# Rescheduling of the step plan: feature turns, FFN weight preparation, the first batch's projections and the ending, with finer waits in the down projection

A Trainium2 kernel in raw Bass, reviewed for correctness before it was run.

## The reference

~~~python
import numpy as np
import jax
import jax.numpy as jnp
def _softmax(x, axis=-1):
    return jax.nn.softmax(x, axis=axis)
def _gelu(x):
    return jax.nn.gelu(x, approximate=True)
def _silu(x):
    return jax.nn.silu(x)
def _sigmoid(x):
    return jax.nn.sigmoid(x)
def _layernorm(x, axis=-1, eps=1e-05):
    m = jnp.mean(x, axis=axis, keepdims=True)
    v = jnp.var(x, axis=axis, keepdims=True)
    return (x - m) / jnp.sqrt(v + eps)
def _scatter_add(tgt, idx, src, axis=0):
    return tgt.at[idx].add(src)
def _segment_sum(src, seg, n):
    return jax.ops.segment_sum(src, seg, n)
kernel_name = 'mk_seq_postln_d1_jaxref_r4_934021'
def setup_inputs(seed: int=0):
    np.random.seed(seed)
    _w = jnp.asarray
    def _L0_attn_setup():
        import jax, jax.numpy as jnp
        import numpy as np
        B, T, D_MODEL = (2, 256, 256)
        H, DEPTH = (8, 5)
        DH = D_MODEL // H
        key = jax.random.key(seed)
        k_x, k_wp, k_bp, k_wv, k_wo = jax.random.split(key, 5)
        x = jax.random.normal(k_x, (B, T, D_MODEL), dtype=jnp.float32)
        Wp = jax.random.normal(k_wp, (D_MODEL, H * DEPTH), dtype=jnp.float32) * 0.02
        bp = jnp.zeros((H * DEPTH,), dtype=jnp.float32)
        Wv = jax.random.normal(k_wv, (D_MODEL, D_MODEL), dtype=jnp.float32) * 0.02
        Wo = jax.random.normal(k_wo, (D_MODEL, D_MODEL), dtype=jnp.float32) * 0.02
        return {'x': x, 'Wp': Wp, 'bp': bp, 'Wv': Wv, 'Wo': Wo}
    _L0_attn_in = _L0_attn_setup()
    def _L0_ffn_setup():
        import jax, jax.numpy as jnp
        import numpy as np
        DIM = 256
        HIDDEN = 768
        SCALE = 1.0 / 127.0
        def _dequant(w_int, dtype):
            return w_int.astype(dtype) * jnp.asarray(SCALE, dtype)
        key = jax.random.key(seed)
        k_x, k_g, k_u, k_d = jax.random.split(key, 4)
        x = jax.random.normal(k_x, (4, 512, DIM), dtype=jnp.float32)
        w_gate = jax.random.randint(k_g, (HIDDEN, DIM), -127, 128, dtype=jnp.int32)
        w_up = jax.random.randint(k_u, (HIDDEN, DIM), -127, 128, dtype=jnp.int32)
        w_down = jax.random.randint(k_d, (DIM, HIDDEN), -127, 128, dtype=jnp.int32)
        return {'x': x, 'w_gate': w_gate, 'w_up': w_up, 'w_down': w_down}
    _L0_ffn_in = _L0_ffn_setup()
    _d = {'L0_attn_x': _L0_attn_in['x'], 'L0_attn_Wp': _L0_attn_in['Wp'], 'L0_attn_bp': _L0_attn_in['bp'], 'L0_attn_Wv': _L0_attn_in['Wv'], 'L0_attn_Wo': _L0_attn_in['Wo'], 'L0_ffn_w_gate': _L0_ffn_in['w_gate'], 'L0_ffn_w_up': _L0_ffn_in['w_up'], 'L0_ffn_w_down': _L0_ffn_in['w_down']}
    _x0 = _d['L0_attn_x']
    _d['L0_attn_x'] = jax.random.normal(jax.random.fold_in(jax.random.key(seed), 1), (8, 1024, 256), dtype=_x0.dtype)
    del _x0
    return _d
def reference(L0_attn_x, L0_attn_Wp, L0_attn_bp, L0_attn_Wv, L0_attn_Wo, L0_ffn_w_gate, L0_ffn_w_up, L0_ffn_w_down):
    def _L0_attn_ref(x, Wp, bp, Wv, Wo):
        import jax, jax.numpy as jnp
        import numpy as np
        B, T, D_MODEL = (2, 256, 256)
        H, DEPTH = (8, 5)
        DH = D_MODEL // H
        Bx, Tx, d = x.shape
        paths = jax.nn.sigmoid(x @ Wp + bp)
        paths = paths.reshape(Bx, Tx, H, DEPTH).transpose(0, 2, 1, 3)
        pq = paths[:, :, :, None, :]
        pk = paths[:, :, None, :, :]
        agree = pq * pk + (1.0 - pq) * (1.0 - pk)
        sim = jnp.cumprod(agree, axis=-1).sum(axis=-1) / DEPTH
        mask = jnp.triu(jnp.ones((Tx, Tx), dtype=bool), k=1)
        sim = jnp.where(mask[None, None], -jnp.inf, sim)
        attn = jax.nn.softmax(sim, axis=-1)
        V = (x @ Wv).reshape(Bx, Tx, H, DH).transpose(0, 2, 1, 3)
        ctx = jnp.einsum('bhqk,bhkd->bhqd', attn, V)
        ctx = ctx.transpose(0, 2, 1, 3).reshape(Bx, Tx, d)
        return ctx @ Wo
    def _L0_ffn_ref(x, w_gate, w_up, w_down):
        import jax, jax.numpy as jnp
        import numpy as np
        DIM = 256
        HIDDEN = 768
        SCALE = 1.0 / 127.0
        def _dequant(w_int, dtype):
            return w_int.astype(dtype) * jnp.asarray(SCALE, dtype)
        wg = _dequant(w_gate, x.dtype)
        wu = _dequant(w_up, x.dtype)
        wd = _dequant(w_down, x.dtype)
        gate = jnp.einsum('bsd,hd->bsh', x, wg)
        up = jnp.einsum('bsd,hd->bsh', x, wu)
        h = jax.nn.silu(gate) * up
        return jnp.einsum('bsh,dh->bsd', h, wd)
    x = L0_attn_x
    x = _layernorm(x + _L0_attn_ref(x, L0_attn_Wp, L0_attn_bp, L0_attn_Wv, L0_attn_Wo), axis=-1)
    x = _layernorm(x + _L0_ffn_ref(x, L0_ffn_w_gate, L0_ffn_w_up, L0_ffn_w_down), axis=-1)
    return x
_drawn_inputs = setup_inputs
def setup_inputs(seed=0):
    import zlib
    import numpy as np
    out = dict(_drawn_inputs(seed))
    spreads = {'L0_attn_bp': (0.0, 0.8)}
    factors = {'L0_attn_Wp': 8.0, 'L0_attn_Wv': 4.439, 'L0_attn_Wo': 4.431}
    for name, (base, spread) in spreads.items():
        noise = np.random.default_rng([zlib.crc32(name.encode()), seed]).standard_normal(out[name].shape)
        drawn = base * np.exp(spread * noise) if base else spread * noise
        out[name] = jnp.asarray(drawn.astype(out[name].dtype))
    for name, factor in factors.items():
        out[name] = (out[name] * factor).astype(out[name].dtype)
    return out
~~~

## The kernel before

This version passed the check below.

Parts that the change does not touch are left out, as marked.

~~~python
from contextlib import ExitStack
import concourse.bass as bass
from concourse import mybir
P = 128
ALU = mybir.AluOpType
ACT = mybir.ActivationFunctionType
AX = mybir.AxisListType
F32 = mybir.dt.float32
F16 = mybir.dt.float16
BF16 = mybir.dt.bfloat16
I32 = mybir.dt.int32
RMAX = bass.bass_isa.ReduceOp.max
DEPTH = 5
NF = 2 ** DEPTH
QUANT = 1.0 / 127.0
EPS = 1e-5
CH = 512
P_SLOTS = 3
HSLOTS = 3
LAG = 2
def seq_postln_kernel(nc, x, xT, Wp, bp, Wv, Wo, wgT, wuT, wdT, out):
    B, T, D = x.shape
    H = Wp.shape[1] // DEPTH
    DH = D // H
    F = wgT.shape[1]
    NT = T // P
    KD = D // P
    NG = H // 4
    NC = T // CH
    TC = CH // P
    M1 = F // P
    HD = H * DEPTH
    HT = NT // 2
    VZ = D + HD
    assert DH == 32 and NF == 32 and KD == 2 and NG == 2 and NC == 2 and M1 == 6 and NT == 8
    CHUNKS = [(c, g) for c in range(NC) for g in range(NG)]
    STEPS = [(q, c, g, j) for q, (c, g) in enumerate(CHUNKS) for j in range(TC * (c + 1))]
    NS = len(STEPS)
    NQ = len(CHUNKS)
    DIAG = [i for i, (q, c, g, j) in enumerate(STEPS) if j >= TC * c]
    LAST = {q: max(i for i, s in enumerate(STEPS) if s[0] == q) for q in range(NQ)}
    GROUP_END = {g: max(i for i, s in enumerate(STEPS) if s[2] == g) + 1 for g in range(NG)}
    GATES = NC * M1
    STACK_DMAS = 4 * 2
    SPLIT_AT = (0, 1, 9, 12)
    def gate_pair(d, n):
        return [("gate", d, n), ("tanh", d, n), ("up", d, n), ("hidden", d, n)]
    def halves(d, n):
        return [("hid_hi", d, n), ("hid_lo", d, n)]
    def turn_x1(d, c):
        return [(kind, d, c, k) for k in range(KD) for kind in ("turn_x1", "split_x1")]
    def turn_f(d, g, c):
        return [("turn_f", d, g, c), ("phi", d, g, c)]
    def vz(d, *tiles):
        return [(kind, d, t) for t in tiles for kind in ("vz", "vz_out")]
    def project(d, c):
        return [(kind, d, c, s) for s in range(2) for kind in ("project", "residual")]
    def down(d, c, s):
        return [("down", d, c, s), ("ffn_residual", d, c, s)]
    def norm(ln, d, c):
        return [("stats", ln, d, c), ("rsqrt", ln, d, c)]
    BETWEEN = {
        0: [("stack", 0, 1)] + down(-1, 0, 0),
        1: down(-1, 0, 1) + norm(1, -1, 0),
        2: vz(1, 0, 1, 2) + [("apply", 1, -1, 0), ("store", -1, 0)],
        3: project(-1, 1) + norm(0, -1, 1),
        4: vz(1, 3, 4, 5) + [("load_x", 0), ("apply", 0, -1, 1), ("bias", 1, 0), ("squash", 1, 0)],
        5: vz(1, 6, 7) + [("features", 1, 0)],
        6: turn_x1(-1, 1) + [("load_xT", 2), ("bias", 1, 1), ("squash", 1, 1)]
            + turn_f(1, 0, 0) + turn_f(1, 1, 0) + [("features", 1, 1)],
        7: gate_pair(-1, 6),
        8: gate_pair(-1, 7) + halves(-1, 6) + turn_f(1, 0, 1) + [("phi_store", 1, 0)],
        9: gate_pair(-1, 8) + halves(-1, 7) + turn_f(1, 1, 1) + [("phi_store", 1, 1)],
        10: gate_pair(-1, 9) + halves(-1, 8),
        11: project(0, 0) + halves(-1, 9) + norm(0, 0, 0),
        12: gate_pair(-1, 10) + [("apply", 0, 0, 0)],
        13: gate_pair(-1, 11) + halves(-1, 10),
        14: turn_x1(0, 0) + halves(-1, 11),
        15: down(-1, 1, 0),
        16: [("stack", 1, 0)] + down(-1, 1, 1) + norm(1, -1, 1),
        17: gate_pair(0, 0) + [("apply", 1, -1, 1), ("store", -1, 1)],
        18: gate_pair(0, 1) + halves(0, 0),
        19: gate_pair(0, 2) + halves(0, 1),
        20: gate_pair(0, 3) + halves(0, 2),
        21: gate_pair(0, 4) + halves(0, 3),
        22: gate_pair(0, 5) + halves(0, 4),
        23: halves(0, 5),
    }
    BATCH_AT = {"stats": 2, "rsqrt": 2, "apply": 2}
    LAST_BETWEEN = {
        17: gate_pair(0, 0) + [("apply", 1, -1, 1), ("store", -1, 1)],
        18: halves(0, 0),
        19: gate_pair(0, 1),
        20: halves(0, 1),
        21: gate_pair(0, 2),
        22: halves(0, 2),
        23: [],
    }
    def ending():
        b = B - 1
        return ([("weigh", b, NS - 3)] + gate_pair(b, 3) + [("weigh", b, NS - 2), ("weigh", b, NS - 1)] + halves(b, 3)
                + [("normalise", b, NQ - 1)] + gate_pair(b, 4) + halves(b, 4) + gate_pair(b, 5) + halves(b, 5)
                + project(b, 1) + norm(0, b, 1) + down(b, 0, 0) + [("apply", 0, b, 1)]
                + turn_x1(b, 1) + down(b, 0, 1)
                + gate_pair(b, 6) + gate_pair(b, 7) + halves(b, 6) + gate_pair(b, 8) + halves(b, 7)
                + norm(1, b, 0) + gate_pair(b, 9) + halves(b, 8) + [("apply", 1, b, 0), ("store", b, 0)]
                + gate_pair(b, 10) + halves(b, 9) + gate_pair(b, 11) + halves(b, 10) + halves(b, 11)
                + [step for s in range(2) for step in down(b, 1, s)
                   + [("stats_half", b, 1, s), ("apply_half", b, 1, s), ("store_half", b, 1, s)]])
    def between(b, i):
        found = []
        for what, *n in (LAST_BETWEEN if b == B - 1 and i in LAST_BETWEEN else FIRST_BETWEEN if b == 0 and i in FIRST_BETWEEN else BETWEEN)[i]:
            at = BATCH_AT.get(what, 1) - 1
            n[at] += b
            if 0 <= n[at] < B and (what not in ("load_x", "load_xT", "stack") or n[at] > 0):
                found += [(what, *n)]
        return found
    def first_projections():
        def paths(c):
            return [("paths", 0, c), ("bias", 0, c), ("squash", 0, c), ("features", 0, c)]
        return ([("scale",)] + paths(0) + vz(0, 0) + turn_f(0, 0, 0) + [("phi_store", 0, 0, 0), ("stack", 0, 0, 0)]
                + turn_f(0, 1, 0) + paths(1) + vz(0, 1) + [("phi_store", 0, 1, 0), ("stack", 0, 1, 0)]
                + turn_f(0, 0, 1) + turn_f(0, 1, 1) + vz(0, 2, 3)
                + [("phi_store", 0, 0, 1), ("phi_store", 0, 1, 1), ("stack", 0, 0, 1), ("stack", 0, 1, 1), ("load_rest",)])
    FIRST_BETWEEN = {
        0: vz(0, 4), 1: vz(0, 5), 2: vz(0, 6), 3: vz(0, 7) + [("load_xT", 1)], 4: [], 5: [],
        6: vz(1, 0, 1, 2),
        7: vz(1, 3, 4, 5) + [("bias", 1, 0), ("squash", 1, 0)],
        8: vz(1, 6, 7) + [("load_xT", 2), ("features", 1, 0), ("bias", 1, 1), ("squash", 1, 1)],
        9: [("features", 1, 1)],
        10: turn_f(1, 0, 0) + turn_f(1, 1, 0),
        13: turn_f(1, 0, 1) + [("phi_store", 1, 0)],
        14: turn_f(1, 1, 1) + turn_x1(0, 0) + [("phi_store", 1, 1)],
    }
    def attention(s):
        b, i = divmod(s, NS)
        plan = []
        if b < B:
            plan += [("scores", b, i), ("exps", b, i)]
            if i in DIAG:
                plan += [("mask", b, i)]
            if s in SPLIT_AT:
                plan += [("weights", SPLIT_AT.index(s))]
        plan += between(b, i)
        if LAG <= s < B * NS - 1:
            b, i = divmod(s - LAG, NS)
            plan += [("weigh", b, i)] + [("normalise", b, q) for q in range(NQ) if LAST[q] == i]
        return plan
    PLAN = first_projections()
    for s in range(B * NS):
        PLAN += attention(s)
    ENDING = len(PLAN)
    PLAN += ending()
    FIRST_GATE = min(n for n, e in enumerate(PLAN) if e[0] == "gate")
    MISC, misc_uses, turn = {}, [0] * 6, 0
    for at, (what, *n) in enumerate(PLAN):
        if what in ("paths", "scale", "vz", "turn_f", "project", "turn_x1", "gate", "up", "down"):
            k = turn % (2 if at < ENDING else 6)
            MISC[(what, *n)] = (k, misc_uses[k])
            misc_uses[k] += 1
            turn += 1
    TURNS = {tuple(n): at for at, n in enumerate([n for what, *n in PLAN if what == "turn_f"])}
    NORM = {tuple(n): at for at, n in enumerate([n for what, *n in PLAN if what == "stats"])}
    with ExitStack() as ctx:
        def sb(name, shape, dt):
            return ctx.enter_context(nc.sbuf_tensor(name, shape, dt))
        def sem(name):
            return ctx.enter_context(nc.semaphore(name))
        xT_sb = sb("xT_sb", [P, KD, T], F32)
        x_sb = sb("x_sb", [P, NT, D], F32)
        vz_sb = sb("vz_sb", [P, 2, NT, VZ], F32)
        z_sb = sb("z_sb", [P, NT, HD], F32)
        u_sb = sb("u_sb", [P, NT * H, DEPTH], F32)
        feat = sb("feat", [P, NT * H, NF], F32)
        phi_hi = sb("phi_hi", [P, NG, T], F16)
        phi_lo = sb("phi_lo", [P, NG, T], F16)
# ... lines 177 to 187 left out
        WN = KD * F
        HB = M1 * CH // 2
        work = sb("work", [P, 2 * HB + (2 + 2 + HSLOTS) * CH], F32)
        hid_hi = work[:, 0:HB].bitcast(F16).rearrange("p (m n) -> p m n", m=M1)
        hid_lo = work[:, HB:2 * HB].bitcast(F16).rearrange("p (m n) -> p m n", m=M1)
        tanh_g = work[:, 2 * HB:2 * HB + 2 * CH].rearrange("p (s n) -> p s n", s=2)
        gated = work[:, 2 * HB + 2 * CH:2 * HB + 4 * CH].rearrange("p (s n) -> p s n", s=2)
# ... lines 195 to 219 left out
        slot = [ctx.enter_context(nc.psum_tensor(f"slot{n}", [P, 2, CH], F32)) for n in range(2)]
        ctx_ps = ctx.enter_context(nc.psum_tensor("ctx_ps", [P, CH], F32))
        den_ps = ctx.enter_context(nc.psum_tensor("den_ps", [P, CH], F32))
        misc = [ctx.enter_context(nc.psum_tensor(f"misc{n}", [P, CH], F32)) for n in range(2)]
# ... lines 224 to 264 left out
        hid_hi_ready = sem("hid_hi_ready")
        hid_lo_ready = sem("hid_lo_ready")
        split_step = sem("split_step")
        w_max_ready = sem("w_max_ready")
# ... lines 269 to 271 left out
        phi_dram = nc.dram_tensor("phi_dram", (2, H * NF, T), F16, kind="Internal").ap()
# ... lines 273 to 277 left out
        def _(sp):
            def load_xT(b):
                k, n = MISC["vz", b - 1, NT - 1]
                sp.wait_ge(misc_filled[k], n + 1)
                sp.dma_start(xT_sb[:, :, :], xT_v[b, :, :, :]).then_inc(xT_in, 16)
            def load_x(b):
                k, n = MISC["project", b - 1, 1, 1]
                sp.wait_ge(misc_drained[k], n + 1)
                sp.dma_start(x_sb[:, :, :], x_v[b, :, :, :]).then_inc(x_in, 16)
            def phi_store(b, g, c=None):
                for half in range(NC) if c is None else (c,):
                    k, n = MISC["turn_f", b, g, half]
                    sp.wait_ge(misc_drained[k], n + 1)
                if b == 1:
                    for half in range(NC):
                        sp.wait_ge(first_stacks_in[g][half], 16 * STACK_DMAS)
                elif b >= 2:
                    sp.wait_ge(stacks_in[g], 16 * STACK_DMAS * (b - 1))
                cols = slice(0, T) if c is None else slice(CH * c, CH * (c + 1))
                done = phi_stored[g] if c is None else first_phi_stored[g][c]
                for r, part in enumerate((phi_hi, phi_lo)):
                    sp.dma_start(phi_dram[r, g * P:(g + 1) * P, cols], part[:, g, cols]).then_inc(done, 16)
            def stack(b, g, c=None):
                if b >= 1:
                    sp.wait_ge(slot_filled[1], NS * (b - 1) + GROUP_END[g])
                if c is None:
                    sp.wait_ge(phi_stored[g], 16 * 2 * b)
                else:
                    sp.wait_ge(first_phi_stored[g][c], 16 * 2)
                done = stacks_in[g] if c is None else first_stacks_in[g][c]
                cols = slice(0, T) if c is None else slice(CH * c, CH * (c + 1))
                for q in range(4):
                    for dest, r in ((key_stack, q // 2), (query_stack, q % 2)):
                        sp.dma_start(dest[32 * q:32 * q + 32, 4 * g:4 * g + 4, cols],
                                     phi_dram[r, g * P:(g + 1) * P, cols].rearrange("(h p) n -> p h n", p=NF))\
                            .then_inc(done, 16)
            def store_half(b, c, s):
                sp.wait_ge(ln_done, TC * len(NORM) + 2 * (s + 1))
                tiles = slice(TC * c + 2 * s, TC * c + 2 * s + 2)
                sp.dma_start(out_v[b, :, tiles, :], x1[:, tiles, :]).then_inc(out_stored[c], 16)
            def store(b, c):
                sp.wait_ge(ln_done, TC * (NORM[1, b, c] + 1))
                sp.dma_start(out_v[b, :, TC * c:TC * (c + 1), :],
# ... lines 321 to 326 left out
            for n, w in enumerate((wgT, wuT)):
                sp.dma_start(w_int[n].rearrange("p (k n) -> p k n", k=KD),
                             w.rearrange("(k p) n -> p k n", p=P)).then_inc(ints_in, 16)
            def load_rest():
                sp.dma_start(w_int[2].rearrange("p (m n) -> p m n", m=M1),
                             wdT.rearrange("(m p) n -> p m n", p=P)).then_inc(wd_in, 16)
                sp.dma_start(wo_sb[:, :, :], Wo.rearrange("(k p) n -> p k n", p=P)).then_inc(wo_in, 16)
                sp.dma_start(x_sb[:, :, :], x_v[0, :, :, :]).then_inc(x_in, 16)
            for what, *n in PLAN:
                if what == "load_xT":
                    load_xT(*n)
                elif what == "load_x":
                    load_x(*n)
                elif what == "phi_store":
                    phi_store(*n)
                elif what == "stack":
                    stack(*n)
                elif what == "load_rest":
                    load_rest()
                elif what == "store":
                    store(*n)
                elif what == "store_half":
                    store_half(*n)
            for c in range(NC):
                sp.wait_ge(out_stored[c], 16 * (B + (c == NC - 1)))
        @block.gpsimd
        def _(pool):
            pool.memset(ident[:, :], 0.0).then_inc(ident_ready, 1)
            pool.memset(neg_half[:, :], -0.5).then_inc(consts_ready, 1)
            pool.memset(ones[:, :], 1.0).then_inc(consts_ready, 1)
            pool.wait_ge(ident_ready, 1)
            pool.affine_select(out=ident[:, :], in_=ident[:, :], compare_op=ALU.not_equal, fill=1.0,
                               base=0, pattern=[[-1, P]], channel_multiplier=1).then_inc(ident_ready, 1)
            def mask(b, i):
                q, c, g, j = STEPS[i]
                off = P * j - CH * c
                s = NS * b + i
                for p in range(2):
                    pool.wait_ge(slot_drained[p], s + 1)
                tile = probs[:, s % P_SLOTS, :, off:off + P]
                pool.affine_select(out=tile, in_=tile, compare_op=ALU.is_ge, fill=0.0, base=0,
                                   pattern=[[0, 4], [1, P]], channel_multiplier=-1).then_inc(masked, 1)
            def rsqrt(ln, b, c):
                pool.wait_ge(var_ready, NORM[ln, b, c] + 1)
                pool.tensor_tensor(rstd[:, :], var_eps[:, :], neg_half[:, :], ALU.pow).then_inc(rstd_ready, 1)
            def rsqrt_half(b, c, s):
                pool.wait_ge(var_ready, len(NORM) + s + 1)
                cols = slice(2 * s, 2 * s + 2)
                pool.tensor_tensor(rstd[:, cols], var_eps[:, cols], neg_half[:, cols], ALU.pow).then_inc(rstd_ready, 1)
            def hidden_lo(b, n):
                pool.wait_ge(hid_hi_ready, GATES * b + n + 1)
                pool.tensor_tensor(hid_lo[:, n % M1, :], hid[:, n % HSLOTS, :],
                                   hid_hi[:, n % M1, :], ALU.subtract).then_inc(hid_lo_ready, 1)
            for what, *n in PLAN:
                if what == "mask":
                    mask(*n)
                elif what == "rsqrt":
                    rsqrt(*n)
                elif what == "stats_half":
                    rsqrt_half(*n)
                elif what == "hid_lo":
                    hidden_lo(*n)
                elif what == "weights" and n[0] == 2:
                    pool.wait_ge(w_max_ready, 4)
                    pool.partition_all_reduce(w_gmax[:, :], w_max[:, :], P, RMAX).then_inc(w_gmax_ready, 1)
        @block.scalar
        def _(act):
            def vz_out(b, t):
                k, n = MISC["vz", b, t]
                act.wait_ge(misc_filled[k], n + 1)
                cols = D if b == 0 else VZ
                act.activation(vz_sb[:, b % 2, t, 0:cols], misc[k][:, 0:cols], ACT.Copy).then_inc(misc_drained[k], 1)
            def squash(b, h):
                act.wait_ge(z_ready, 2 * b + h + 1)
                act.activation(u_sb[:, HT * H * h:HT * H * (h + 1), :].rearrange("p a d -> p (a d)"),
                               z_sb[:, HT * h:HT * (h + 1), :].rearrange("p t n -> p (t n)"),
                               ACT.Tanh, scale=0.5).then_inc(u_ready, 1)
            def phi_high(b, g, c):
                k, n = MISC["turn_f", b, g, c]
                act.wait_ge(misc_filled[k], n + 1)
                if b == 0 and g == 0 and c == 0:
                    act.wait_ge(scale_ready, 1)
                if b >= 1 and c == 0:
                    if b == 1:
                        for half in range(NC):
                            act.wait_ge(first_phi_stored[g][half], 16 * 2)
                    else:
                        act.wait_ge(phi_stored[g], 16 * 2 * (b - 1))
                act.activation(phi_hi[:, g, CH * c:CH * (c + 1)], misc[k][:, :], ACT.Copy,
                               scale=feat_scale[:, 0:1]).then_inc(phi_hi_ready, 1)
            def exps(b, i):
                q, c, g, j = STEPS[i]
                off = max(P * j - CH * c, 0)
                s = NS * b + i
                if s >= P_SLOTS:
                    act.wait_ge(pv_done, s - P_SLOTS + 1)
# ... lines 423 to 426 left out
            def x1_high(b, c, k2):
                k, n = MISC["turn_x1", b, c, k2]
                act.wait_ge(misc_filled[k], n + 1)
                act.activation(x1T_hi[:, k2, CH * c:CH * (c + 1)], misc[k][:, :],
                               ACT.Copy).then_inc(x1T_hi_ready, 1)
            def gate_tanh(b, n):
                k, u = MISC["gate", b, n]
                act.wait_ge(misc_filled[k], u + 1)
                act.activation(tanh_g[:, n % 2, :], misc[k][:, :], ACT.Tanh,
                               scale=0.5 * QUANT).then_inc(tanh_ready, 1)
            def hidden_hi(b, n):
                k, u = MISC["up", b, n]
                act.wait_ge(misc_drained[k], u + 1)
                act.activation(hid_hi[:, n % M1, :], hid[:, n % HSLOTS, :], ACT.Copy).then_inc(hid_hi_ready, 1)
            for what, *n in PLAN:
                if what == "vz_out":
                    vz_out(*n)
                elif what == "squash":
                    squash(*n)
                elif what == "phi":
                    phi_high(*n)
# ... lines 448 to 451 left out
                elif what == "tanh":
                    gate_tanh(*n)
                elif what == "hid_hi":
                    hidden_hi(*n)
        @block.vector
        def _(dve):
            def bias_add(b, h):
                if b == 0:
                    k, n = MISC["paths", 0, h]
                    if h == 0:
                        dve.wait_ge(bp_in, 16)
# ... lines 463 to 468 left out
                    dve.sem_inc(z_ready, 1)
                    return
                for t in (HT * (h + 1) - 2, HT * (h + 1) - 1):
                    k, n = MISC["vz", b, t]
                    dve.wait_ge(misc_drained[k], n + 1)
                dve.tensor_tensor(z_sb[:, HT * h:HT * (h + 1), :], vz_sb[:, b % 2, HT * h:HT * (h + 1), D:VZ],
                                  bp_sb[:, :].rearrange("p (a n) -> p a n", a=1).to_broadcast([P, HT, HD]),
                                  ALU.add).then_inc(z_ready, 1)
            def features(b, h):
                rows = slice(HT * H * h, HT * H * (h + 1))
                dve.wait_ge(u_ready, 2 * b + h + 1)
# ... lines 480 to 486 left out
            def phi_low(b, g, c):
                k, n = MISC["turn_f", b, g, c]
                cols = slice(CH * c, CH * (c + 1))
                dve.wait_ge(phi_hi_ready, TURNS[b, g, c] + 1)
# ... lines 491 to 493 left out
            def normalise(b, q):
                c, g = CHUNKS[q]
                Q = NQ * b + q
                dve.wait_ge(pv_done, NS * b + LAST[q] + 1)
                if Q >= 1:
                    dve.wait_ge(ctxT_ready, Q)
# ... lines 500 to 510 left out
            def residual(b, c, s):
                k, n = MISC["project", b, c, s]
                t = TC * c + 2 * s
                if s == 0:
# ... lines 515 to 520 left out
            def ffn_residual(b, c, s):
                k, n = MISC["down", b, c, s]
                t = TC * c + 2 * s
                dve.wait_ge(misc_filled[k], n + 1)
# ... lines 525 to 528 left out
            def stats(ln, b, c):
# ... lines 530 to 532 left out
                for s in range(TC // 2):
                    k, n = MISC[("project", "down")[ln], b, c, s]
                    dve.wait_ge(misc_drained[k], n + 1)
                    for t in (2 * s, 2 * s + 1):
# ... lines 537 to 541 left out
                dve.tensor_scalar(var_eps[:, :], mv[:, :, 1], EPS, None, ALU.add).then_inc(var_ready, 1)
            def stats_half(b, c, s):
                done = len(NORM)
                k, n = MISC["down", b, c, s]
                dve.wait_ge(misc_drained[k], n + 1)
                if s == 0:
# ... lines 548 to 554 left out
                dve.tensor_scalar(var_eps[:, 2 * s:2 * s + 2], mv[:, 2 * s:2 * s + 2, 1], EPS, None,
                                  ALU.add).then_inc(var_ready, 1)
            def apply_half(b, c, s):
                dve.wait_ge(rstd_ready, len(NORM) + s + 1)
                for t in (2 * s, 2 * s + 1):
                    row = x1[:, TC * c + t, :]
                    dve.tensor_scalar(row, row, mv[:, t, 0:1], rstd[:, t:t + 1],
                                      ALU.subtract, ALU.mult).then_inc(ln_done, 1)
            def apply(ln, b, c):
                dve.wait_ge(rstd_ready, NORM[ln, b, c] + 1)
                for t in range(TC):
# ... lines 566 to 568 left out
            def x1_low(b, c, k2):
                k, n = MISC["turn_x1", b, c, k2]
                cols = slice(CH * c, CH * (c + 1))
                dve.wait_ge(x1T_hi_ready, KD * (NC * b + c) + k2 + 1)
                dve.tensor_tensor(x1T_lo[:, k2, cols], misc[k][:, :], x1T_hi[:, k2, cols],
                                  ALU.subtract).then_inc(misc_drained[k], 1)
            def hidden(b, n):
                at = GATES * b + n
                k, u = MISC["gate", b, n]
                dve.wait_ge(tanh_ready, at + 1)
                if at >= 2:
                    k2, u2 = MISC[("up", *divmod(at - 2, GATES))]
                    dve.wait_ge(misc_drained[k2], u2 + 1)
                dve.scalar_tensor_tensor(out=gated[:, n % 2, :], in0=tanh_g[:, n % 2, :], scalar=1.0,
# ... lines 583 to 586 left out
                dve.wait_ge(misc_filled[k], u + 1)
                if at >= HSLOTS:
                    dve.wait_ge(hid_lo_ready, at - HSLOTS + 1)
                dve.scalar_tensor_tensor(out=hid[:, n % HSLOTS, :], in0=gated[:, n % 2, :],
                                         scalar=hid_scale[:, 0:1], in1=misc[k][:, :],
                                         op0=ALU.mult, op1=ALU.mult).then_inc(misc_drained[k], 1)
            def constants():
# ... lines 594 to 599 left out
                ins.then_inc(consts_ready, 1)
                k, n = MISC["scale",]
                dve.wait_ge(misc_filled[k], n + 1)
                dve.tensor_copy(feat_scale[:, :], misc[k][:, 0:1]).then_inc(misc_drained[k], 1)
# ... lines 604 to 652 left out
            for what, *n in PLAN:
                if what == "scale":
                    constants()
                elif what == "bias":
                    bias_add(*n)
                elif what == "features":
                    features(*n)
                elif what == "phi":
                    phi_low(*n)
                elif what == "weights":
                    if n[0] < 3:
                        split_weight(*n)
                    else:
                        ffn_scales()
                elif what == "normalise":
                    normalise(*n)
                elif what == "residual":
                    residual(*n)
                elif what == "stats":
                    stats(*n)
                elif what == "apply":
                    apply(*n)
                elif what == "stats_half":
                    stats_half(*n)
                elif what == "apply_half":
                    apply_half(*n)
                elif what == "split_x1":
                    x1_low(*n)
# ... lines 681 to 685 left out
        def _(pe):
            def claim(*name):
# ... lines 688 to 690 left out
                elif k >= 2:
                    pe.wait_ge(slot_drained[(k - 2) // 2], B * NS)
                return k
            def scale():
                pe.wait_ge(consts_ready, 3)
                pe.wait_ge(ident_ready, 2)
                k, _ = MISC["scale",]
                pe.matmul(misc[k][:, 0:1], scale_row[:, :], ones[0:1, 0:1], start=True, stop=True)\
                    .then_inc(misc_filled[k], 1)
            def paths(b, h):
                k = claim("paths", b, h)
                if h == 0:
                    pe.wait_ge(wp_in, 16)
# ... lines 704 to 710 left out
            def project_in(b, t):
                k = claim("vz", b, t)
                if t == 0:
                    if b == 0:
                        pe.wait_ge(wv_in, 16)
                    else:
                        pe.wait_ge(xT_in, 16 * b)
                cols = D if b == 0 else VZ
                for d in range(KD):
                    mm = pe.matmul(misc[k][:, 0:cols], xT_sb[:, d, t * P:(t + 1) * P], wvp_sb[:, d, 0:cols],
                                   start=(d == 0), stop=(d == KD - 1))
                mm.then_inc(misc_filled[k], 1)
            def turn_features(b, g, c):
                pe.wait_ge(feat_ready, DEPTH * (2 * b + c + 1))
                tiles = feat[:, :, :].rearrange("p (t h) f -> p t (h f)", h=H)
                k = claim("turn_f", b, g, c)
                for t in range(TC):
                    mm = pe.transpose(misc[k][:, t * P:(t + 1) * P],
                                      tiles[:, TC * c + t, g * P:(g + 1) * P], ident[:, :])
                mm.then_inc(misc_filled[k], 1)
            def scores(b, i):
                q, c, g, j = STEPS[i]
                off = max(P * j - CH * c, 0)
                s = NS * b + i
                if j == 0 and b == 0:
                    pe.wait_ge(first_stacks_in[g][c], 16 * STACK_DMAS)
                elif j == 0 and c == 0:
                    pe.wait_ge(stacks_in[g], 16 * STACK_DMAS * b)
                for p in range(2):
# ... lines 740 to 745 left out
                    mm.then_inc(slot_filled[p], 1)
            def weigh(b, i):
                q, c, g, j = STEPS[i]
                off = max(P * j - CH * c, 0)
                first, final = j == 0, j == TC * (c + 1) - 1
                s = NS * b + i
                if b == 0 and g == 0 and j >= TC * c:
                    k, n = MISC["vz", 0, j]
                    pe.wait_ge(misc_drained[k], n + 1)
                elif i == 0:
                    pe.wait_ge(u_ready, 2 * (b + 1))
                if i in DIAG:
                    pe.wait_ge(masked, len(DIAG) * b + DIAG.index(i) + 1)
                else:
                    for p in range(2):
                        pe.wait_ge(slot_drained[p], s + 1)
                for sums, taken in ((ctx_ps, ctx_out), (den_ps, den_out)):
                    if first and NQ * b + q >= 1:
                        pe.wait_ge(taken, NQ * b + q)
                    for k in range(4):
                        h = 4 * g + k
                        w = vz_sb[:, b % 2, j, 32 * h:32 * h + 32] if taken is ctx_out else ones[:, :]
                        mm = pe.matmul(sums[32 * k:32 * k + 32, off:CH], w,
                                       probs[:, s % P_SLOTS, k, off:CH], start=first, stop=final)
                mm.then_inc(pv_done, 1)
            def project(b, c, s):
                if s == 0:
                    pe.wait_ge(ctxT_ready, NQ * b + NG * (c + 1))
                    if b == 0 and c == 0:
                        pe.wait_ge(wo_in, 16)
                k = claim("project", b, c, s)
                for t in (2 * s, 2 * s + 1):
                    for g in range(NG):
                        mm = pe.matmul(misc[k][:, (t % 2) * D:(t % 2 + 1) * D],
                                       ctxT[:, g, t * P:(t + 1) * P], wo_sb[:, g, :],
                                       start=(g == 0), stop=(g == NG - 1))
                mm.then_inc(misc_filled[k], 1)
            def turn_x1(b, c, k2):
                pe.wait_ge(ln_done, TC * (NORM[0, b, c] + 1))
                k = claim("turn_x1", b, c, k2)
                for t in range(TC):
                    mm = pe.transpose(misc[k][:, t * P:(t + 1) * P],
                                      x1[:, TC * c + t, k2 * P:(k2 + 1) * P], ident[:, :])
                mm.then_inc(misc_filled[k], 1)
            def gate_up(what, b, n, parts):
                w = ("gate", "up").index(what)
                c, m = divmod(n, M1)
                if w == 0 and m == 0:
                    for k2 in range(KD):
                        k, u = MISC["turn_x1", b, c, k2]
                        pe.wait_ge(misc_drained[k], u + 1)
                k = claim(what, b, n)
                terms = [(a, e, d) for e in range(parts) for d in range(KD) for a in (x1T_hi, x1T_lo)]
                for at, (a, e, d) in enumerate(terms):
                    mm = pe.matmul(misc[k][:, :], w_parts[:, w, e, d * F + m * P:d * F + (m + 1) * P],
                                   a[:, d, CH * c:CH * (c + 1)], start=(at == 0), stop=(at == len(terms) - 1))
                mm.then_inc(misc_filled[k], 1)
            def down(b, c, s, parts):
                pe.wait_ge(hid_lo_ready, GATES * b + M1 * (c + 1))
                k = claim("down", b, c, s)
                for t in (2 * s, 2 * s + 1):
                    terms = [(a, e, m) for e in range(parts) for m in range(M1) for a in (hid_hi, hid_lo)]
                    for at, (a, e, m) in enumerate(terms):
                        mm = pe.matmul(misc[k][:, (t % 2) * D:(t % 2 + 1) * D],
                                       a[:, m, t * P:(t + 1) * P],
                                       w_parts[:, 2, e, m * D:(m + 1) * D],
                                       start=(at == 0), stop=(at == len(terms) - 1))
                mm.then_inc(misc_filled[k], 1)
            def walk(plan, parts=None):
                for what, *n in plan:
                    if what == "scale":
                        scale()
                    elif what == "paths":
                        paths(*n)
                    elif what == "vz":
                        project_in(*n)
                    elif what == "turn_f":
                        turn_features(*n)
                    elif what == "scores":
                        scores(*n)
                    elif what == "weigh":
                        weigh(*n)
                    elif what == "project":
                        project(*n)
                    elif what == "turn_x1":
                        turn_x1(*n)
                    elif what in ("gate", "up"):
                        gate_up(what, *n, parts)
                    elif what == "down":
                        down(*n, parts)
            walk(PLAN[:FIRST_GATE])
            pe.wait_ge(weights_split, 1)
            rest_left = pe.value_load(wide[0:1, 0:1], min_val=0, max_val=1)
            with pe.If(rest_left == 0):
                walk(PLAN[FIRST_GATE:], 1)
            with pe.Else():
                walk(PLAN[FIRST_GATE:], 3)
_OUTS = [((8, 1024, 256), 'float32')]
def kernel(L0_attn_x, L0_attn_Wp, L0_attn_bp, L0_attn_Wv, L0_attn_Wo, L0_ffn_w_gate, L0_ffn_w_up, L0_ffn_w_down):
# ... lines 845 to 857 left out
    for name, a in lay.items():
        a = _np.ascontiguousarray(a)
        arrays[f"in_{name}_dram"] = a
        args.append(nc.dram_tensor(f"in_{name}_dram", a.shape, _mybir.dt.from_np(a.dtype), kind="ExternalInput").ap())
    for i, (shape, dtype) in enumerate(_OUTS):
        dt = _mybir.dt.from_np(_np.dtype(dtype))
        args.append(nc.dram_tensor(f"out_{i}_dram", shape, dt, kind="ExternalOutput").ap())
    seq_postln_kernel(nc, *args)
    r = _run(nc, [arrays], core_ids=[0])
    return r.results[0]["out_0_dram"]
~~~

## The change

The change moves work between attention steps so that TensorE has fewer gaps. The next batch's feature turns go later, around steps 15, 16 and 23. The four weight-preparation entries leave the fixed `SPLIT_AT` steps and become ordinary entries of the first batch's table. The ending delays some gate pairs and norms, and `down` now waits for each hidden block in turn instead of for all six.

~~~diff
--- before.py
+++ after.py
@@ -41,9 +41,8 @@
     LAST = {q: max(i for i, s in enumerate(STEPS) if s[0] == q) for q in range(NQ)}
     GROUP_END = {g: max(i for i, s in enumerate(STEPS) if s[2] == g) + 1 for g in range(NG)}
     GATES = NC * M1
     STACK_DMAS = 4 * 2
-    SPLIT_AT = (0, 1, 9, 12)
     def gate_pair(d, n):
         return [("gate", d, n), ("tanh", d, n), ("up", d, n), ("hidden", d, n)]
     def halves(d, n):
         return [("hid_hi", d, n), ("hid_lo", d, n)]
@@ -65,47 +64,88 @@
         2: vz(1, 0, 1, 2) + [("apply", 1, -1, 0), ("store", -1, 0)],
         3: project(-1, 1) + norm(0, -1, 1),
         4: vz(1, 3, 4, 5) + [("load_x", 0), ("apply", 0, -1, 1), ("bias", 1, 0), ("squash", 1, 0)],
         5: vz(1, 6, 7) + [("features", 1, 0)],
-        6: turn_x1(-1, 1) + [("load_xT", 2), ("bias", 1, 1), ("squash", 1, 1)]
-            + turn_f(1, 0, 0) + turn_f(1, 1, 0) + [("features", 1, 1)],
+        6: turn_x1(-1, 1) + [("load_xT", 2), ("bias", 1, 1), ("squash", 1, 1), ("features", 1, 1)],
         7: gate_pair(-1, 6),
-        8: gate_pair(-1, 7) + halves(-1, 6) + turn_f(1, 0, 1) + [("phi_store", 1, 0)],
-        9: gate_pair(-1, 8) + halves(-1, 7) + turn_f(1, 1, 1) + [("phi_store", 1, 1)],
+        8: gate_pair(-1, 7) + halves(-1, 6),
+        9: gate_pair(-1, 8) + halves(-1, 7),
         10: gate_pair(-1, 9) + halves(-1, 8),
         11: project(0, 0) + halves(-1, 9) + norm(0, 0, 0),
         12: gate_pair(-1, 10) + [("apply", 0, 0, 0)],
         13: gate_pair(-1, 11) + halves(-1, 10),
         14: turn_x1(0, 0) + halves(-1, 11),
-        15: down(-1, 1, 0),
-        16: [("stack", 1, 0)] + down(-1, 1, 1) + norm(1, -1, 1),
-        17: gate_pair(0, 0) + [("apply", 1, -1, 1), ("store", -1, 1)],
-        18: gate_pair(0, 1) + halves(0, 0),
+        15: turn_f(1, 0, 0) + down(-1, 1, 0),
+        16: turn_f(1, 0, 1) + down(-1, 1, 1) + norm(1, -1, 1) + [("phi_store", 1, 0)],
+        17: gate_pair(0, 0),
+        18: [("stack", 1, 0)] + gate_pair(0, 1) + halves(0, 0) + [("apply", 1, -1, 1), ("store", -1, 1)],
         19: gate_pair(0, 2) + halves(0, 1),
         20: gate_pair(0, 3) + halves(0, 2),
         21: gate_pair(0, 4) + halves(0, 3),
         22: gate_pair(0, 5) + halves(0, 4),
-        23: halves(0, 5),
+        23: halves(0, 5) + turn_f(1, 1, 0) + turn_f(1, 1, 1) + [("phi_store", 1, 1)],
     }
     BATCH_AT = {"stats": 2, "rsqrt": 2, "apply": 2}
     LAST_BETWEEN = {
-        17: gate_pair(0, 0) + [("apply", 1, -1, 1), ("store", -1, 1)],
-        18: halves(0, 0),
+        17: gate_pair(0, 0),
+        18: halves(0, 0) + [("apply", 1, -1, 1), ("store", -1, 1)],
         19: gate_pair(0, 1),
         20: halves(0, 1),
-        21: gate_pair(0, 2),
-        22: halves(0, 2),
-        23: [],
+        21: [], 22: [], 23: [],
     }
     def ending():
         b = B - 1
-        return ([("weigh", b, NS - 3)] + gate_pair(b, 3) + [("weigh", b, NS - 2), ("weigh", b, NS - 1)] + halves(b, 3)
-                + [("normalise", b, NQ - 1)] + gate_pair(b, 4) + halves(b, 4) + gate_pair(b, 5) + halves(b, 5)
-                + project(b, 1) + norm(0, b, 1) + down(b, 0, 0) + [("apply", 0, b, 1)]
-                + turn_x1(b, 1) + down(b, 0, 1)
+        return ([("weigh", b, NS - 3)] + gate_pair(b, 2) + [("weigh", b, NS - 2), ("weigh", b, NS - 1)] + halves(b, 2)
+                + [("normalise", b, NQ - 1)] + gate_pair(b, 3) + halves(b, 3) + gate_pair(b, 4) + halves(b, 4)
+                + project(b, 1) + norm(0, b, 1) + gate_pair(b, 5) + halves(b, 5) + [("apply", 0, b, 1)]
+                + down(b, 0, 0) + turn_x1(b, 1) + down(b, 0, 1)
                 + gate_pair(b, 6) + gate_pair(b, 7) + halves(b, 6) + gate_pair(b, 8) + halves(b, 7)
-                + norm(1, b, 0) + gate_pair(b, 9) + halves(b, 8) + [("apply", 1, b, 0), ("store", b, 0)]
-                + gate_pair(b, 10) + halves(b, 9) + gate_pair(b, 11) + halves(b, 10) + halves(b, 11)
+                + gate_pair(b, 9) + halves(b, 8) + gate_pair(b, 10) + halves(b, 9) + gate_pair(b, 11) + halves(b, 10)
+                + halves(b, 11) + norm(1, b, 0) + [("apply", 1, b, 0), ("store", b, 0)]
+                + [step for s in range(2) for step in down(b, 1, s)
+                   + [("stats_half", b, 1, s), ("apply_half", b, 1, s), ("store_half", b, 1, s)]])
+    def between(b, i):
+        found = []
+        for what, *n in (LAST_BETWEEN if b == B - 1 and i in LAST_BETWEEN else FIRST_BETWEEN if b == 0 and i in FIRST_BETWEEN else BETWEEN)[i]:
+            at = BATCH_AT.get(what, 1) - 1
+            n[at] += b
+            if 0 <= n[at] < B and (what not in ("load_x", "load_xT", "stack") or n[at] > 0):
+                found += [(what, *n)]
+        return found
+    def first_projections():
+        def paths(c):
+            return [("paths", 0, c), ("bias", 0, c), ("squash", 0, c), ("features", 0, c)]
+        return ([("scale",)] + paths(0) + vz(0, 0) + turn_f(0, 0, 0) + [("phi_store", 0, 0, 0), ("stack", 0, 0, 0)]
+                + turn_f(0, 1, 0) + paths(1) + vz(0, 1) + [("phi_store", 0, 1, 0), ("stack", 0, 1, 0)]
+                + turn_f(0, 0, 1) + turn_f(0, 1, 1)
+                + [("phi_store", 0, 0, 1), ("phi_store", 0, 1, 1), ("stack", 0, 0, 1), ("stack", 0, 1, 1)])
+    FIRST_BETWEEN = {
+        0: vz(0, 2) + [("weights", 0)], 1: vz(0, 3) + [("weights", 1)], 2: vz(0, 4), 3: vz(0, 5), 4: vz(0, 6),
+        5: vz(0, 7) + [("load_xT", 1), ("load_rest", 0)], 6: [], 7: [],
+        8: vz(1, 0, 1),
+        9: vz(1, 2, 3) + [("bias", 1, 0), ("squash", 1, 0)],
+        10: vz(1, 4, 5) + [("features", 1, 0)],
+        12: vz(1, 6, 7) + [("apply", 0, 0, 0), ("load_xT", 2), ("bias", 1, 1), ("squash", 1, 1)],
+        13: [("features", 1, 1)],
+        14: turn_x1(0, 0) + [("weights", 2)],
+        15: turn_f(1, 0, 0) + [("weights", 3)],
+    }
+    LAST_BETWEEN = {
+        17: gate_pair(0, 0),
+        18: halves(0, 0) + [("apply", 1, -1, 1), ("store", -1, 1)],
+        19: gate_pair(0, 1),
+        20: halves(0, 1),
+        21: [], 22: [], 23: [],
+    }
+    def ending():
+        b = B - 1
+        return ([("weigh", b, NS - 3)] + gate_pair(b, 2) + [("weigh", b, NS - 2), ("weigh", b, NS - 1)] + halves(b, 2)
+                + [("normalise", b, NQ - 1)] + gate_pair(b, 3) + halves(b, 3) + gate_pair(b, 4) + halves(b, 4)
+                + project(b, 1) + norm(0, b, 1) + gate_pair(b, 5) + halves(b, 5) + [("apply", 0, b, 1)]
+                + down(b, 0, 0) + turn_x1(b, 1) + down(b, 0, 1)
+                + gate_pair(b, 6) + gate_pair(b, 7) + halves(b, 6) + gate_pair(b, 8) + halves(b, 7)
+                + gate_pair(b, 9) + halves(b, 8) + gate_pair(b, 10) + halves(b, 9) + gate_pair(b, 11) + halves(b, 10)
+                + halves(b, 11) + norm(1, b, 0) + [("apply", 1, b, 0), ("store", b, 0)]
                 + [step for s in range(2) for step in down(b, 1, s)
                    + [("stats_half", b, 1, s), ("apply_half", b, 1, s), ("store_half", b, 1, s)]])
     def between(b, i):
         found = []
@@ -127,21 +167,16 @@
         6: vz(1, 0, 1, 2),
         7: vz(1, 3, 4, 5) + [("bias", 1, 0), ("squash", 1, 0)],
         8: vz(1, 6, 7) + [("load_xT", 2), ("features", 1, 0), ("bias", 1, 1), ("squash", 1, 1)],
         9: [("features", 1, 1)],
-        10: turn_f(1, 0, 0) + turn_f(1, 1, 0),
-        13: turn_f(1, 0, 1) + [("phi_store", 1, 0)],
-        14: turn_f(1, 1, 1) + turn_x1(0, 0) + [("phi_store", 1, 1)],
     }
     def attention(s):
         b, i = divmod(s, NS)
         plan = []
         if b < B:
             plan += [("scores", b, i), ("exps", b, i)]
             if i in DIAG:
                 plan += [("mask", b, i)]
-            if s in SPLIT_AT:
-                plan += [("weights", SPLIT_AT.index(s))]
         plan += between(b, i)
         if LAG <= s < B * NS - 1:
             b, i = divmod(s - LAG, NS)
             plan += [("weigh", b, i)] + [("normalise", b, q) for q in range(NQ) if LAST[q] == i]
@@ -385,9 +420,9 @@
                 elif what == "stats_half":
                     rsqrt_half(*n)
                 elif what == "hid_lo":
                     hidden_lo(*n)
-                elif what == "weights" and n[0] == 2:
+                elif what == "weights" and n == [2]:
                     pool.wait_ge(w_max_ready, 4)
                     pool.partition_all_reduce(w_gmax[:, :], w_max[:, :], P, RMAX).then_inc(w_gmax_ready, 1)
         @block.scalar
         def _(act):
@@ -800,13 +835,14 @@
                     mm = pe.matmul(misc[k][:, :], w_parts[:, w, e, d * F + m * P:d * F + (m + 1) * P],
                                    a[:, d, CH * c:CH * (c + 1)], start=(at == 0), stop=(at == len(terms) - 1))
                 mm.then_inc(misc_filled[k], 1)
             def down(b, c, s, parts):
-                pe.wait_ge(hid_lo_ready, GATES * b + M1 * (c + 1))
                 k = claim("down", b, c, s)
                 for t in (2 * s, 2 * s + 1):
                     terms = [(a, e, m) for e in range(parts) for m in range(M1) for a in (hid_hi, hid_lo)]
                     for at, (a, e, m) in enumerate(terms):
+                        if t == 0 and e == 0 and a is hid_hi:
+                            pe.wait_ge(hid_lo_ready, GATES * b + M1 * c + m + 1)
                         mm = pe.matmul(misc[k][:, (t % 2) * D:(t % 2 + 1) * D],
                                        a[:, m, t * P:(t + 1) * P],
                                        w_parts[:, 2, e, m * D:(m + 1) * D],
                                        start=(at == 0), stop=(at == len(terms) - 1))
~~~

## The check

The check is the build for the chip, then a run in the instruction-level simulator with its race detector on. The run must end, and the outputs must be finite and agree with the reference within bounds. The ways it can end:

A. it passes
B. a data race: two accesses to the same memory (SBUF, PSUM or DRAM) that nothing orders, a PSUM bank conflict among them
C. a semaphore race: a wait that different increments can meet, or an increment or clear that is not ordered with a wait and can change what the wait sees
D. deadlock or hang: instructions wait on each other for ever, whether the build finds the cycle, the simulator stops, or the run times out
E. NaN or inf turns up in an output or on the way
F. wrong values: finite, but they differ from the reference by more than the check allows
G. a read of memory that was never written or still holds another tile's data, or an access out of bounds
H. the build refuses the kernel: no space, an operand or instruction that the hardware rules do not allow, or a check of the builder such as low-precision accumulation
I. the chip stops the program with an error

## The review, before the run

**Which plan is actually built.** This is the riskiest part, because every engine's program is a walk over `PLAN`. The new text defines `between`, `first_projections`, `FIRST_BETWEEN`, `LAST_BETWEEN` and `ending`, and later definitions of the same names follow. The two `LAST_BETWEEN` tables and the two `ending` bodies agree, so repeating them does no harm.

`first_projections` and `FIRST_BETWEEN` do not agree. The new `FIRST_BETWEEN` begins `0: vz(0, 2) + [("weights", 0)]`. The older table survives below it, beginning `0: vz(0, 4), 1: vz(0, 5)` and now ending at `9: [("features", 1, 1)]`. Python keeps the last binding, and `between` looks the name up when it is called. The older table and the older `first_projections` are therefore the ones used.

**Weight entries.** Before, `attention` added `("weights", SPLIT_AT.index(s))` at steps 0, 1, 9 and 12, four entries in all. Those lines are gone. The only remaining source is the shadowed table. `BETWEEN`, `LAST_BETWEEN`, `ending`, the effective `first_projections` and the effective `FIRST_BETWEEN` contain none, so `PLAN` holds zero `weights` entries.

The consequences by engine:
- VectorE never calls `split_weight` or `ffn_scales`, which are reached only through `elif what == "weights"`.
- GpSimd never runs `partition_all_reduce`, because no `weights` entry with `n == [2]` arises.
- TensorE still executes `pe.wait_ge(weights_split, 1)` after `walk(PLAN[:FIRST_GATE])`.

The bodies of `split_weight` and `ffn_scales` are not shown. The increment of `weights_split` can hardly live anywhere else, since the wait guards the `value_load` of `wide`, which chooses the one-part or three-part weights.

**Where it would stop.** In batch 0, gates of batch -1 are filtered out, so the first gate is `gate_pair(0, 0)` at step 17. TensorE issues everything up to `scores(0, 17)` and then waits for 1 on a count that stays 0. `weigh(0, 15)` comes after that gate and is never issued.
- ScalarE blocks in `gate_tanh` on `misc_filled`.
- VectorE blocks in `hidden` on `tanh_ready`.
- GpSimd blocks on `hid_hi_ready` or a later mask.
- Sync cannot meet the `out_stored` waits.

The Trainium skill's "Debugging Trainium Hangs" lists an unsatisfiable semaphore wait as a kernel-level cause of a hang.

**Could something fail earlier?**
- Plan lookups: the surviving old `first_projections` has `vz(0, 2, 3)` and `("load_rest",)`, and the surviving table has `vz(0, 4)` to `vz(0, 7)`. All eight tiles exist, and `load_rest()` takes no argument. No key is missing from `MISC`, `TURNS` or `NORM`.
- Project and norm of batch 0: `normalise` for q=1 lands at step 9, `project(0, 0)` is at 11, `apply` at 12 and `turn_x1` at 14. This is safe.
- Feature turns of batch 1: `features(1, 1)` is at step 9 and the first turn at 15, guarded by `feat_ready`. Overwriting `phi_hi` waits on `first_phi_stored`, each group still turns c=0 first, and VectorE follows through `phi_hi_ready`. This is safe.
- `phi_store(1, 0)` waits on both turns' `misc_drained` and on `first_stacks_in`. This is safe.
- `misc` banks: `MISC` is recomputed from the new order, and the visible TensorE uses after the first one, `scale`, still go through `claim`. No new bank conflict appears.
- `wide`, `hid_scale` and the split weights are never written, but every read shown comes after the blocked wait. An unwritten read should not come first.

**`down` waits.** `GATES * b + M1 * c + m + 1` runs over the six blocks when `t == 0`. The s=1 call has t=2 and 3 and no wait, but it always follows s=0 on the same in-order engine. This is safe on its own.

**Steady state and ending.** `stack(1, 0)` at step 18 needs 16 scored steps, and `GROUP_END[0]` is 16. In the ending, `halves(b, 6)` follows both `down(b, 0, *)` calls through `up`. Neither place is a concern.

The least trusted place is the surviving older `FIRST_BETWEEN` together with the removal of `SPLIT_AT`.

Chances: A 2%, B 2%, C 1%, D 91%, E 0.5%, F 1%, G 1%, H 1%, I 0.5%.

Forecast: D.

## The result

The version deadlocked.

~~~text
DeadlockException: Deadlock detected!
simulate(): machine quiescent with 9 timeline(s) still parked — deadlock:
  core 0 I-1186: parked on SemWait { wait: SyncWait { sync_type: semaphore, id: 128, ant_name: Some("misc1_filled"), wait_mode: sem_ge_imm, wait_value: Some(15), wait_reg: None }, receive_overhead_ns: 8 }
  core 0 I-1188: parked on DeviceAcquire { device: Engine { engine: Activation, component: WAIT_STAGE }, role: OTHER, parts: DeviceParts { mask: 65535, mode: 0 } }
  core 0 I-132: parked on SemWait { wait: SyncWait { sync_type: semaphore, id: 134, ant_name: Some("misc1_drained"), wait_mode: sem_ge_imm, wait_value: Some(21), wait_reg: None }, receive_overhead_ns: 0 }
  core 0 I-2814: parked on SemWait { wait: SyncWait { sync_type: semaphore, id: 160, ant_name: Some("tanh_ready"), wait_mode: sem_ge_imm, wait_value: Some(1), wait_reg: None }, receive_overhead_ns: 7 }
  core 0 I-2816: parked on DeviceAcquire { device: Engine { engine: DVE, component: WAIT_STAGE }, role: OTHER, parts: DeviceParts { mask: 65535, mode: 0 } }
  core 0 I-434: parked on SemWait { wait: SyncWait { sync_type: semaphore, id: 162, ant_name: Some("hid_hi_ready"), wait_mode: sem_ge_imm, wait_value: Some(1), wait_reg: None }, receive_overhead_ns: 35 }
  core 0 I-436: parked on DeviceAcquire { device: Engine { engine: Pool, component: WAIT_STAGE }, role: OTHER, parts: DeviceParts { mask: 65535, mode: 0 } }
  core 0 I-438: parked on DeviceAcquire { device: Engine { engine: Pool, component: WAIT_STAGE }, role: OTHER, parts: DeviceParts { mask: 65535, mode: 0 } }
  core 0 I-5221: parked on SemWait { wait: SyncWait { sync_type: semaphore, id: 168, ant_name: Some("weights_split"), wait_mode: sem_ge_imm, wait_value: Some(1), wait_reg: None }, receive_overhead_ns: 12 }
  The program has branches, so an instruction said to be still to come may never run.
  Core 0: PE is stuck at I-5221 (TensorLoad, kernel.py:874): weights_split (Sem168) is 0 and must be >= 1. Nothing found on this core adds to it.
  Core 0: DVE is stuck at I-2814 (TensorScalarPtr, kernel.py:617): tanh_ready (Sem160) is 0 and must be >= 1. ACT I-1186 (Activation, kernel.py:470) would add 1, but ACT is stuck at it; 95 more instructions would add to it.
  Core 0: ACT is stuck at I-1186 (Activation, kernel.py:470): misc1_filled (Sem128) is 14 and must be >= 15. PE I-5237 (Matmult, kernel.py:835) would add 1, but comes 8 instructions after I-5221, where PE is stuck; 339 more instructions would add to it.
[cut]
~~~

## The repair

A later version passed the same check. Against the failing version:

~~~diff
--- before.py
+++ after.py
@@ -122,58 +122,18 @@
         0: vz(0, 2) + [("weights", 0)], 1: vz(0, 3) + [("weights", 1)], 2: vz(0, 4), 3: vz(0, 5), 4: vz(0, 6),
         5: vz(0, 7) + [("load_xT", 1), ("load_rest", 0)], 6: [], 7: [],
         8: vz(1, 0, 1),
         9: vz(1, 2, 3) + [("bias", 1, 0), ("squash", 1, 0)],
         10: vz(1, 4, 5) + [("features", 1, 0)],
         12: vz(1, 6, 7) + [("apply", 0, 0, 0), ("load_xT", 2), ("bias", 1, 1), ("squash", 1, 1)],
         13: [("features", 1, 1)],
         14: turn_x1(0, 0) + [("weights", 2)],
         15: turn_f(1, 0, 0) + [("weights", 3)],
-    }
-    LAST_BETWEEN = {
-        17: gate_pair(0, 0),
-        18: halves(0, 0) + [("apply", 1, -1, 1), ("store", -1, 1)],
-        19: gate_pair(0, 1),
-        20: halves(0, 1),
-        21: [], 22: [], 23: [],
-    }
-    def ending():
-        b = B - 1
-        return ([("weigh", b, NS - 3)] + gate_pair(b, 2) + [("weigh", b, NS - 2), ("weigh", b, NS - 1)] + halves(b, 2)
-                + [("normalise", b, NQ - 1)] + gate_pair(b, 3) + halves(b, 3) + gate_pair(b, 4) + halves(b, 4)
-                + project(b, 1) + norm(0, b, 1) + gate_pair(b, 5) + halves(b, 5) + [("apply", 0, b, 1)]
-                + down(b, 0, 0) + turn_x1(b, 1) + down(b, 0, 1)
-                + gate_pair(b, 6) + gate_pair(b, 7) + halves(b, 6) + gate_pair(b, 8) + halves(b, 7)
-                + gate_pair(b, 9) + halves(b, 8) + gate_pair(b, 10) + halves(b, 9) + gate_pair(b, 11) + halves(b, 10)
-                + halves(b, 11) + norm(1, b, 0) + [("apply", 1, b, 0), ("store", b, 0)]
-                + [step for s in range(2) for step in down(b, 1, s)
-                   + [("stats_half", b, 1, s), ("apply_half", b, 1, s), ("store_half", b, 1, s)]])
-    def between(b, i):
-        found = []
-        for what, *n in (LAST_BETWEEN if b == B - 1 and i in LAST_BETWEEN else FIRST_BETWEEN if b == 0 and i in FIRST_BETWEEN else BETWEEN)[i]:
-            at = BATCH_AT.get(what, 1) - 1
-            n[at] += b
-            if 0 <= n[at] < B and (what not in ("load_x", "load_xT", "stack") or n[at] > 0):
-                found += [(what, *n)]
-        return found
-    def first_projections():
-        def paths(c):
-            return [("paths", 0, c), ("bias", 0, c), ("squash", 0, c), ("features", 0, c)]
-        return ([("scale",)] + paths(0) + vz(0, 0) + turn_f(0, 0, 0) + [("phi_store", 0, 0, 0), ("stack", 0, 0, 0)]
-                + turn_f(0, 1, 0) + paths(1) + vz(0, 1) + [("phi_store", 0, 1, 0), ("stack", 0, 1, 0)]
-                + turn_f(0, 0, 1) + turn_f(0, 1, 1) + vz(0, 2, 3)
-                + [("phi_store", 0, 0, 1), ("phi_store", 0, 1, 1), ("stack", 0, 0, 1), ("stack", 0, 1, 1), ("load_rest",)])
-    FIRST_BETWEEN = {
-        0: vz(0, 4), 1: vz(0, 5), 2: vz(0, 6), 3: vz(0, 7) + [("load_xT", 1)], 4: [], 5: [],
-        6: vz(1, 0, 1, 2),
-        7: vz(1, 3, 4, 5) + [("bias", 1, 0), ("squash", 1, 0)],
-        8: vz(1, 6, 7) + [("load_xT", 2), ("features", 1, 0), ("bias", 1, 1), ("squash", 1, 1)],
-        9: [("features", 1, 1)],
     }
     def attention(s):
         b, i = divmod(s, NS)
         plan = []
         if b < B:
             plan += [("scores", b, i), ("exps", b, i)]
             if i in DIAG:
                 plan += [("mask", b, i)]
         plan += between(b, i)
~~~

## Why

**The fault.** After the change, the file defines `FIRST_BETWEEN` twice in the same function. The new table holds the only weight-preparation entries, `[("weights", 0)]` to `[("weights", 3)]`. The older table below it, beginning `0: vz(0, 4), 1: vz(0, 5)`, was only trimmed and not removed. Python keeps the last binding, and `between` looks the name up when it is called, so the older table feeds `PLAN`.

The change also deletes `SPLIT_AT` and the two lines `if s in SPLIT_AT:` and `plan += [("weights", SPLIT_AT.index(s))]`. `PLAN` therefore holds no `weights` entry. VectorE never reaches `split_weight` or `ffn_scales`, and GpSimd never reaches `partition_all_reduce`.

**Order of events.** TensorE issues `walk(PLAN[:FIRST_GATE])`, which ends in step 17 of batch 0, and then meets `pe.wait_ge(weights_split, 1)`. This is the waiter. There is no holder further along: the tool says `weights_split (Sem168) is 0 and must be >= 1. Nothing found on this core adds to it.`

The other engines stop behind it:
- ScalarE is in `gate_tanh` for the first gate. Counting the `misc` users of the effective plan:
  - 11 come from `first_projections`.
  - 12 are `vz` entries at steps 0 to 8.
  - 2 are `project`, 2 are `turn_x1` and 2 are `turn_f`.
  - That makes 29 before the gate, so the gate has turn index 29. This is bank 1 and its 15th use, which matches `misc1_filled (Sem128) is 14 and must be >= 15`. The matmul that would add 1 comes after TensorE's wait in code order.
- VectorE is in `hidden` for that gate, waiting for `tanh_ready` to reach 1, which ScalarE would supply.
- GpSimd waits for `hid_hi_ready` to reach 1, for `halves(0, 0)` at step 18.
- Sync waits for `misc1_drained` to reach 21. The twelve gate and up entries of steps 17 to 22 take indices 29 to 40, and `turn_f(1, 1, 0)` has index 41, the 21st use of bank 1. This is the wait in `phi_store(1, 1)` at step 23.

This is not a cycle. It is one wait without a producer and four engines downstream of it.

**The repair.** It deletes the whole second block. Removing the second `FIRST_BETWEEN` is what cures the fault: the four `weights` entries enter `PLAN` at steps 0, 1, 14 and 15, before the gate at step 17. The wait in TensorE is untouched, so the missing work is restored and the check is not merely silenced.

Removing the second `first_projections` belongs with it. That copy issues `vz(0, 2, 3)` and `("load_rest",)`, which the new table issues again at steps 0, 1 and 5. Keeping it beside the new table would duplicate them (not run).

Removing the second `LAST_BETWEEN`, `ending` and `between` does nothing to the plan, because those copies equal the ones that remain. The finer waits in `down` and `n == [2]` stay as they were and have nothing to do with the hang.

**Not settled.** The bodies of `split_weight` and `ffn_scales` are left out, so which call raises `weights_split` is inferred. The tool output is cut.

## On a chip

Yes, a chip should hang too, though this was not run. The code shows TensorE waiting for a count, the tool found no instruction on this core that raises it, and the Trainium skill's "Debugging Trainium Hangs" lists unsatisfiable semaphore waits among the causes of hangs.

## The review in hindsight

The review was right. The deciding step was asking which of two same-named tables the program is built from ("Python keeps the last binding"), then counting: "`PLAN` holds zero `weights` entries". It set that against the unchanged `pe.wait_ge(weights_split, 1)`, and the tool's report on Sem168 confirms it.

It also placed the stop correctly, at the first gate in step 17, and named what ScalarE and VectorE wait on. For GpSimd it left two choices, "`hid_hi_ready` or a later mask". The plan order decides this: `halves(0, 0)` stands at step 18 and the next mask at step 20, so it is `hid_hi_ready`.

One detail was loose. "Sync cannot meet the `out_stored` waits" is true, but Sync stops earlier, in `phi_store(1, 1)` on `misc1_drained` at 21. Counting the bank turns to step 23 would have shown it. This does not affect the forecast.

## What to carry to other kernels

When a change moves plan entries from code into tables, list the names that are bound more than once in the scope, and evaluate the binding in force when each name is looked up. Then count the entries of each kind that the final plan holds. For every semaphore wait that stays, check that the increments the built plan still issues reach its value and do not themselves stand behind that wait. A deleted or shadowed producer can leave a wait that nothing meets, and the other engines can park behind it.
